# A change to a kernel

A Trainium2 kernel in raw Bass. Each change is traced through the code before it is run; then its result is given, and at the end why.

## The inputs

From the reference program:

~~~python
kernel_name = 'mk_prb_d1_jaxref_r8_0e0523'
~~~

The reference program's inputs, by name, type and shape:

~~~text
L0_attn_x: float32 [32, 256, 128]
L0_attn_Wq: float32 [128, 128]
L0_attn_bq: float32 [128]
L0_attn_Wk: float32 [128, 128]
L0_attn_bk: float32 [128]
L0_attn_Wv: float32 [128, 128]
L0_attn_bv: float32 [128]
L0_attn_Wl: float32 [128, 128]
L0_attn_bl: float32 [128]
L0_attn_Wo: float32 [128, 128]
L0_attn_bo: float32 [128]
L0_ffn_gate_w: float32 [128, 8]
L0_ffn_gate_b: float32 [8]
L0_ffn_w1: float32 [8, 128, 512]
L0_ffn_b1: float32 [8, 512]
L0_ffn_w2: float32 [8, 512, 128]
L0_ffn_b2: float32 [8, 128]
L0_ffn_ln_g: float32 [128]
L0_ffn_ln_b: float32 [128]
~~~

## The kernel

This version passes the check below. Parts that the changes do not touch are left out, as marked.

~~~python
from contextlib import ExitStack
import numpy as np
import concourse.bass as bass
from concourse import mybir
from concourse.alu_op_type import AluOpType as ALU
F32 = mybir.dt.float32
F32R = mybir.dt.float32r
ACT = mybir.ActivationFunctionType
AX = mybir.AxisListType
P = 128
D = 128
SEQ = 256
BLK = 512
T = BLK // P
H = 16
HD = D // H
PL = H // 4
E = 8
FF = 512
FC = FF // P
NCH = E * FC
EPS = 1e-5
TEMP = 0.9
SCALE = 1.0 / float(np.sqrt(HD))
RING = 10
HRING = 4
LAG = 8
PSLOTS = 2
UNITS = H
MAX0 = 11
NORM_AT = 4
WO_AT = 8
MT_AT = 28
DOWN_AT = (-1, -1, -1, 1, 3, 5, 7, 9)
GT_AT = 1
ACCT_AT = 11
def build(nc, x, wq, bq, wk, bk, wv, bv, wl, wlp, bl, blp, wo, bo, gate_w, gate_b, w1, b1t, w2, b2t,
          ln_g, ln_b, out):
    NB = x.shape[0] * x.shape[1] // BLK
    x_blk = x.rearrange("(b s) (p u) d -> b p s (u d)", s=2, u=2)
    out_blk = out.rearrange("(b s) (p u) d -> b p s (u d)", s=2, u=2)
    with ExitStack() as ctx:
        def sb(name, shape, dt=F32):
            return ctx.enter_context(nc.sbuf_tensor(name, shape, dt))
        def ps(name, shape):
            return ctx.enter_context(nc.psum_tensor(name, shape, F32))
        def sem(name):
            return ctx.enter_context(nc.semaphore(name))
        q_dram = nc.dram_tensor("q_dram", [4, 24, PL, BLK], F32).ap()
        k_dram = nc.dram_tensor("k_dram", [4, 24, PL, BLK], F32).ap()
        m_dram = nc.dram_tensor("m_dram", [4, PL, BLK], F32).ap()
        g_dram = nc.dram_tensor("g_dram", [E, BLK], F32).ap()
        o_dram = nc.dram_tensor("o_dram", [4, 16, PL, BLK], F32).ap()
        w1_hi, w1_lo = sb("w1_hi", [P, NCH, P], F32R), sb("w1_lo", [P, NCH, P], F32R)
        w2_hi, w2_lo = sb("w2_hi", [P, NCH, P], F32R), sb("w2_lo", [P, NCH, P], F32R)
        wq_hi, wq_lo = sb("wq_hi", [P, D], F32R), sb("wq_lo", [P, D], F32R)
        wk_hi, wk_lo = sb("wk_hi", [P, D], F32R), sb("wk_lo", [P, D], F32R)
# ... lines 58 to 60 left out
        cols = sb("cols", [P, 4])
# ... lines 62 to 67 left out
        lng_bc = sb("lng_bc", [P, D])
        ident = sb("ident", [P, P])
        gw_raw = sb("gw_raw", [P, E])
        before = sb("before", [P, E, E])
# ... lines 72 to 75 left out
        xn = sb("xn", [P, T, D])
        xT_next = sb("xT_next", [P, 2, BLK], F32R)
        xT = sb("xT", [P, 2, BLK], F32R)
        qf, kf = sb("qf", [P, BLK]), sb("kf", [P, BLK])
        Qs, Ks = sb("Qs", [P, PL, BLK], F32R), sb("Ks", [P, PL, BLK], F32R)
        V1 = sb("V1", [P, T, H, 2 * HD])
        mx = sb("mx", [P, T, H])
        mT = sb("mT", [H, BLK], F32R)
        prob = sb("prob", [P, PSLOTS, 2, BLK])
        o_sb = sb("o_sb", [P, PL, BLK])
        q_hl, k_hl = prob[:, 0].bitcast(F32R), prob[:, 1].bitcast(F32R)
        num, den = sb("num", [P, BLK]), sb("den", [P, BLK])
        xres, base = sb("xres", [P, T, D]), sb("base", [P, T, D])
        z, gexp, gate = sb("z", [P, T, E]), sb("gexp", [P, T, E]), sb("gate", [P, T, E])
# ... lines 90 to 92 left out
        G = sb("G", [P, E, BLK])
        h = sb("h", [P, HRING, BLK])
        h_hi, h_lo = sb("h_hi", [P, RING, BLK], F32R), sb("h_lo", [P, RING, BLK], F32R)
        y_g, accT = sb("y_g", [P, BLK]), sb("accT", [P, BLK])
        stats2, mv2, vare2, rstd2 = sb("stats2", [P, T, 6]), sb("mv2", [P, T, 2]), sb("vare2", [P, T]), sb("rstd2", [P, T])
        fin = sb("fin", [P, T, D])
        up_ps = ps("up_ps", [P, 2, BLK])
        y_ps = ps("y_ps", [P, 2, BLK])
        s_ps = ps("s_ps", [P, 2, 2, BLK])
        a_ps, b_ps = s_ps[:, 1, 0, :], s_ps[:, 1, 1, :]
        accT_ps, xT_ps = y_ps[:, 0, :], y_ps[:, 1, :]
        w_in = sem("w_in")
        stage_in = [sem("stage_in0"), sem("stage_in1")]
        stage_used = sem("stage_used")
# ... lines 107 to 116 left out
        xT_ps_ready = sem("xT_ps_ready")
        xT_step = sem("xT_step")
        qkvg_ps = sem("qkvg_ps")
        qk_out = sem("qk_out")
        qk_split = sem("qk_split")
        v_ready = sem("v_ready")
        z_step = sem("z_step")
        keep_step = sem("keep_step")
        qk_stored = sem("qk_stored")
        qk_loaded = sem("qk_loaded")
        scores_ready = sem("scores_ready")
        max_done = sem("max_done")
        mT_ps_ready = sem("mT_ps_ready")
        mT_ready = sem("mT_ready")
        m_stored = sem("m_stored")
        m_loaded = sem("m_loaded")
        exp_done = sem("exp_done")
        av_done = sem("av_done")
        o_out = sem("o_out")
        o_stored = sem("o_stored")
# ... lines 137 to 139 left out
        base_ready = sem("base_ready")
# ... lines 141 to 149 left out
        lo_done = sem("lo_done")
# ... lines 151 to 153 left out
        ln2_step = sem("ln2_step")
        rstd2_ready = sem("rstd2_ready")
        fin_step = sem("fin_step")
        out_done = sem("out_done")
        W_SMALL = 16 * 18
        LN1, LN2, ZST, KEEP, GST, NORM = 3, 4, 3, 6, 4, 2
        ACC = 2 * E
        def unit(n):
            return n // 4, n % 2 * 2, n // 2 % 2
        def has_max_unit(n):
            return MAX0 <= n < MAX0 + UNITS
# ... lines 165 to 169 left out
        def _(sp):
# ... lines 171 to 177 left out
            sp.dma_start(x_sb[:, :, :].rearrange("p (s u) d -> p s (u d)", s=2), x_blk[0]).then_inc(x_in, 16)
            for n in range(2):
                sp.dma_start(G[:, 4 * n:4 * n + 4, :], halves[n]).then_inc(stage_in[n], 16)
            def block_moves(b, first, x_next):
                s = (lambda v: v) if isinstance(b, int) else sp.snap
                w_split, w_qks, w_max = s(b * 4 + 4), s(b * 96 + 96), s(b + 1)
                w_16, w_prev_max = s(b * 16 + 16), s(b * 2 * UNITS)
                w_olast, w_o4 = s(b * 4 + 4), s(b * 64 + 64)
                w_acc, w_up, w_xt = s(b * ACC), s(b * NCH), s(b * 2 + 2)
                sp.wait_ge(qk_split, w_split)
                for dram, src in ((q_dram, (0, 0, 1)), (k_dram, (0, 1, 0))):
                    t = q_hl if dram is q_dram else k_hl
                    for c in range(3):
                        sp.dma_start(dram[:, 8 * c:8 * c + 8, :, :].rearrange("j r g n -> (r g) j n"),
                                     t[:, src[c], :].bitcast(F32)).then_inc(qk_stored, 16)
                sp.wait_ge(qk_stored, w_qks)
                if not first:
                    sp.wait_ge(scores_ready, w_prev_max)
                for j in range(4):
                    sp.dma_start(Qs[32 * j:32 * j + 24, :, :].bitcast(F32), q_dram[j]).then_inc(qk_loaded, 16)
                    sp.dma_start(Ks[32 * j:32 * j + 24, :, :].bitcast(F32), k_dram[j]).then_inc(qk_loaded, 16)
                sp.wait_ge(mT_ready, w_max)
                sp.dma_start(m_dram.rearrange("j g n -> (j g) n"), mT[:, :].bitcast(F32)).then_inc(m_stored, 16)
                sp.wait_ge(m_stored, w_16)
# ... lines 202 to 213 left out
                if not first:
                    sp.wait_ge(acc_step, w_acc)
                sp.dma_start(G[:, :, :], g_dram.partition_broadcast(P)).then_inc(g_loaded, 16)
                sp.wait_ge(o_out, w_olast)
                for j in range(4):
                    sp.dma_start(o_dram[j], o_sb[32 * j:32 * j + 16, :, :]).then_inc(o_stored, 16)
                sp.wait_ge(o_stored, w_o4)
                sp.dma_start(num[:, :], o_dram[:, 0:8, :, :].rearrange("j r g n -> (r g) j n")).then_inc(o_loaded, 16)
                sp.dma_start(den[:, :], o_dram[:, 8:16, :, :].rearrange("j r g n -> (r g) j n")).then_inc(o_loaded, 16)
            block_moves(0, True, x_blk[1])
            with sp.Fori(0, NB - 2) as i:
                block_moves(i + 1, False, x_blk[2:NB][i])
            block_moves(NB - 1, False, x_blk[NB - 1])
        @block.gpsimd
        def _(pool):
            nc.gpsimd.memset(ident[:, :], 0.0)
# ... lines 230 to 237 left out
            def rstd_of(b):
                pool.wait_ge(ln1_step, b * LN1 + 3)
                nc.gpsimd.tensor_tensor(rstd[:, :], vare[:, :], half[:, :], ALU.pow).then_inc(rstd_ready, 1)
# ... lines 241 to 252 left out
            def rstd2_of(b):
                pool.wait_ge(ln2_step, b * LN2 + 3)
                nc.gpsimd.tensor_tensor(rstd2[:, :], vare2[:, :], half[:, :], ALU.pow).then_inc(rstd2_ready, 1)
            pool.sem_inc(out_done, 16)
            pool.wait_ge(small_ready, 1)
            rstd_of(0)
            residual(0, True)
# ... lines 260 to 264 left out
                        residual(i + 1, False)
                rstd_of(i + 2)
                rstd2_of(i)
            for n in range(NCH):
                low_part(NB - 1, n)
            rstd2_of(NB - 1)
        @block.scalar
        def _(act):
            act.wait_ge(small_ready, 1)
            def take_qk(b):
                act.wait_ge(qkvg_ps, b * 4 + 1)
                nc.scalar.activation(qf[:, :], a_ps[:, :], ACT.Identity, bias=cols[:, 0:1]).then_inc(qk_out, 1)
                act.wait_ge(qkvg_ps, b * 4 + 2)
                nc.scalar.activation(kf[:, :], b_ps[:, :], ACT.Identity, bias=cols[:, 3:4]).then_inc(qk_out, 1)
            def gate_exp(b):
                act.wait_ge(z_step, b * ZST + 2)
                nc.scalar.activation(gexp[:, :, :], z[:, :, :], ACT.Exp, scale=1.0 / TEMP).then_inc(gexp_ready, 1)
            def softmax_exp(b, n):
                act.wait_ge(scores_ready, b * 2 * UNITS + UNITS + n + 1)
                if n >= PSLOTS:
                    act.wait_ge(av_done, b * UNITS + n - PSLOTS + 1)
                nc.scalar.activation(prob[:, n % PSLOTS], s_ps[:, n % 2], ACT.Exp, scale=SCALE).then_inc(exp_done, 1)
            def gelu(b, n):
                act.wait_ge(up_done, b * NCH + n + 1)
                if n >= HRING:
                    act.wait_ge(lo_done, b * NCH + n - HRING + 1)
                nc.scalar.activation(h[:, n % HRING, :], up_ps[:, n % 2, :], ACT.Gelu, bias=b1_sb[:, n:n + 1]).then_inc(gelu_done, 1)
                if n >= RING:
                    act.wait_ge(down_done, b * NCH + n - RING + 1)
                nc.scalar.activation(h_hi[:, n % RING, :], up_ps[:, n % 2, :], ACT.Gelu, bias=b1_sb[:, n:n + 1]).then_inc(gelu_done, 1)
            def softmax_phase(b):
                gate_exp(b)
                for n in range(UNITS):
                    softmax_exp(b, n)
            def store_out(b):
                act.wait_ge(fin_step, b * 2 + 2)
                act.dma_start(out_blk[b], fin[:, :, :].rearrange("p (s u) d -> p s (u d)", s=2)).then_inc(out_done, 16)
            take_qk(0)
            for n in range(2):
                act.wait_ge(stage_used, n + 1)
                act.dma_start(G[:, 4 * n:4 * n + 4, :].rearrange("p a (b c) -> p (a b) c", c=P),
                              halves[2 + n]).then_inc(stage_in[n], 16)
            softmax_phase(0)
            with act.Fori(0, NB - 1) as i:
                for n in range(NCH):
                    gelu(i, n)
                    if n == 1:
                        take_qk(i + 1)
                softmax_phase(i + 1)
                store_out(i)
            for n in range(NCH):
                gelu(NB - 1, n)
            store_out(NB - 1)
            act.wait_ge(out_done, 16 * NB + 16)
        @block.vector
        def _(dve):
            def setup():
                count = [0]
                def step(ins):
                    count[0] += 1
                    ins.then_inc(dve_const, 1)
                def stepped():
                    dve.wait_ge(dve_const, count[0])
                nc.vector.memset(Ks[:, :, :].bitcast(F32), -1.0)
                nc.vector.memset(up_ps[:, :, :], 0.0)
                step(nc.vector.memset(V1[:, :, :, HD:2 * HD], 1.0))
                dve.wait_ge(w_in, W_SMALL)
# ... lines 332 to 371 left out
            def ln1_stats(b):
                dve.wait_ge(x_in, b * 16 + 16)
                norm_stats(b, lambda t: x_sb[:, t, :], stats, mv, vare, ln1_step, LN1)
            def ln1_apply(b):
                dve.wait_ge(rstd_ready, b + 1)
                for t in range(T):
                    last = nc.vector.tensor_scalar(xn[:, t, :], x_sb[:, t, :], mv[:, t, 0:1], rstd[:, t:t + 1],
                                                   ALU.subtract, ALU.mult)
                last.then_inc(xn_ready, 1)
            def take_xT(b, first):
                dve.wait_ge(xT_ps_ready, b + 1)
                if not first:
                    dve.wait_ge(xT_moved, b * 16)
                nc.vector.tensor_copy(xT_next[:, 0, :], xT_ps).then_inc(xT_step, 1)
                dve.wait_ge(xT_step, b * 2 + 1)
                nc.vector.tensor_tensor(xT_next[:, 1, :], xT_ps, xT_next[:, 0, :].bitcast(F32),
                                        ALU.subtract).then_inc(xT_step, 1)
            def split_qk(b):
                for m, (f, hl) in enumerate(((qf, q_hl), (kf, k_hl))):
                    dve.wait_ge(qk_out, b * 2 + m + 1)
                    nc.vector.tensor_copy(hl[:, 0, :], f[:, :]).then_inc(qk_split, 1)
                    dve.wait_ge(qk_split, b * 4 + 2 * m + 1)
                    nc.vector.tensor_tensor(hl[:, 1, :], f[:, :], hl[:, 0, :].bitcast(F32), ALU.subtract).then_inc(qk_split, 1)
            def take_v(b, first):
                dve.wait_ge(qkvg_ps, b * 4 + 3)
                nc.vector.tensor_tensor(V1[:, :, :, 0:HD], a_ps[:, :].rearrange("p (t h d) -> p t h d", t=T, h=H),
                                        v_bias[:, :].rearrange("p (h d) -> p h d", h=H).unsqueeze(1).broadcast_to((P, T, H, HD)),
                                        ALU.add).then_inc(v_ready, 1)
            def take_logits(b):
# ... lines 401 to 429 left out
            def take_mT(b, first):
                dve.wait_ge(mT_ps_ready, b + 1)
                if not first:
                    dve.wait_ge(m_stored, b * 16)
                nc.vector.tensor_copy(mT[:, :], a_ps[0:H, :]).then_inc(mT_ready, 1)
            def gates(b):
                dve.wait_ge(gexp_ready, b + 1)
                nc.vector.tensor_tensor(gexp[:, :, :], gexp[:, :, :], keep[:, :, :], ALU.mult).then_inc(gate_step, 1)
                dve.wait_ge(gate_step, b * GST + 1)
                nc.vector.tensor_reduce(gsum[:, :], gexp[:, :, :], axis=AX.X, op=ALU.add).then_inc(gate_step, 1)
                dve.wait_ge(gate_step, b * GST + 2)
                nc.vector.reciprocal(gsum[:, :], gsum[:, :]).then_inc(gate_step, 1)
                dve.wait_ge(gate_step, b * GST + 3)
                nc.vector.tensor_tensor(gate[:, :, :], gexp[:, :, :], gsum[:, :].unsqueeze(2).broadcast_to((P, T, E)),
                                        ALU.mult).then_inc(gate_step, 1)
            def take_gT(b, first):
                dve.wait_ge(gT_ps_ready, b + 1)
                if not first:
                    dve.wait_ge(g_stored, b * 16)
                nc.vector.tensor_copy(gT[:, :], up_ps[0:E, 1, :]).then_inc(gT_ready, 1)
            def take_o(b, g, first):
                dve.wait_ge(av_done, b * UNITS + 4 * g + 4)
                if g == 0 and not first:
                    dve.wait_ge(o_stored, b * 64)
                nc.vector.tensor_copy(o_sb[:, g, :], up_ps[:, g % 2, :]).then_inc(o_out, 1)
            def attn_norm(b):
                dve.wait_ge(o_loaded, b * 32 + 32)
                nc.vector.reciprocal(den[:, :], den[:, :]).then_inc(norm_step, 1)
                dve.wait_ge(norm_step, b * NORM + 1)
                nc.vector.tensor_tensor(num[:, :], num[:, :], den[:, :], ALU.mult).then_inc(norm_step, 1)
            def attn_add(b):
                dve.wait_ge(wo_ps_ready, b + 1)
                dve.wait_ge(xres_ready, b + 1)
                nc.vector.tensor_tensor(base[:, :, :], b_ps[:, :].rearrange("p (t d) -> p t d", t=T), xres[:, :, :],
                                        ALU.add).then_inc(base_ready, 1)
            def gate_y(b, e):
                if e == 0:
                    dve.wait_ge(g_loaded, b * 16 + 16)
                dve.wait_ge(down_done, b * NCH + FC * (e + 1))
                if e >= 2:
                    dve.wait_ge(acc_step, b * ACC + 2 * e - 1)
                dst = accT[:, :] if e == 0 else y_g[:, :]
                nc.vector.scalar_tensor_tensor(dst, y_ps[:, e % 2, :], b2_sb[:, e:e + 1], G[:, e, :], ALU.add, ALU.mult).then_inc(acc_step, 1)
            def add_y(b, e):
                if e == 0:
                    return
                dve.wait_ge(acc_step, b * ACC + 2 * e)
                nc.vector.tensor_tensor(accT[:, :], accT[:, :], y_g[:, :], ALU.add).then_inc(acc_step, 2 if e == E - 1 else 1)
            def ln2(b):
                dve.wait_ge(accT_ps_ready, b + 1)
                norm_stats(b, lambda t: accT_ps[:, t * D:(t + 1) * D], stats2, mv2, vare2, ln2_step, LN2)
                dve.wait_ge(rstd2_ready, b + 1)
                dve.wait_ge(out_done, b * 16 + 16)
                for t in range(T):
                    last = nc.vector.tensor_scalar(fin[:, t, :], accT_ps[:, t * D:(t + 1) * D], mv2[:, t, 0:1],
                                                   rstd2[:, t:t + 1], ALU.subtract, ALU.mult)
                last.then_inc(ln2_step, 1)
                dve.wait_ge(ln2_step, b * LN2 + 4)
                nc.vector.tensor_tensor(fin[:, :, :], fin[:, :, :], lng_bc[:, :].unsqueeze(1).broadcast_to((P, T, D)),
                                        ALU.mult).then_inc(fin_step, 1)
                dve.wait_ge(fin_step, b * 2 + 1)
                nc.vector.tensor_tensor(fin[:, :, :], fin[:, :, :], base[:, :, :], ALU.add).then_inc(fin_step, 1)
            setup()
            ln1_stats(0)
            ln1_apply(0)
# ... lines 495 to 504 left out
            take_gT(0, True)
            ln1_stats(1)
            ln1_apply(1)
            for g in range(PL):
                take_o(0, g, True)
            take_xT(1, False)
            with dve.Fori(0, NB - 1) as i:
                for n in range(NCH):
                    if n == 2:
                        split_qk(i + 1)
                    if n == 3:
                        take_v(i + 1, False)
                        take_logits(i + 1)
                    if n == NORM_AT:
# ... lines 519 to 529 left out
                gate_y(i, E - 3)
                add_y(i, E - 3)
                gates(i + 1)
                take_gT(i + 1, False)
                gate_y(i, E - 2)
                add_y(i, E - 2)
                take_o(i + 1, 0, False)
                ln1_stats(i + 2)
                ln1_apply(i + 2)
                take_o(i + 1, 1, False)
                gate_y(i, E - 1)
                add_y(i, E - 1)
                take_o(i + 1, 2, False)
                ln2(i)
                take_o(i + 1, 3, False)
                take_xT(i + 2, False)
            last_b = NB - 1
            attn_norm(last_b)
            attn_add(last_b)
            for e in range(E):
                gate_y(last_b, e)
                add_y(last_b, e)
            ln2(last_b)
        @block.tensor
        def _(pe):
            def split_product(dst, w_hi, w_lo, m_hi, m_lo, first=True, last=True):
                nc.tensor.matmul(dst, w_hi, m_hi, start=first, stop=False)
                nc.tensor.matmul(dst, w_lo, m_hi, start=False, stop=False)
                return nc.tensor.matmul(dst, w_hi, m_lo, start=False, stop=last)
# ... lines 559 to 566 left out
                nc.tensor.matmul(b_ps[:, 2 * D:3 * D], base[:, 0, :], xn[:, 3, :], start=True, stop=True)
                nc.tensor.matmul(b_ps[:, 3 * D:3 * D + 1], xres[:, 0, :], cols[:, 1:2], start=True, stop=True).then_inc(setup_pe, 1)
                pe.wait_ge(small_ready, 1)
            def make_xT(b, y_ps_used=None):
                if y_ps_used is not None:
                    pe.wait_ge(*y_ps_used)
                pe.wait_ge(xn_ready, b + 1)
                for t in range(T):
                    last = nc.tensor.transpose(xT_ps[:, t * P:(t + 1) * P], xn[:, t, :], ident[:, :])
                last.then_inc(xT_ps_ready, 1)
            def make_qk(b):
                pe.wait_ge(xT_step, b * 2 + 2)
                split_product(a_ps[:, :], wq_hi[:, :], wq_lo[:, :], xT_next[:, 0, :], xT_next[:, 1, :]).then_inc(qkvg_ps, 1)
                split_product(b_ps[:, :], wk_hi[:, :], wk_lo[:, :], xT_next[:, 0, :], xT_next[:, 1, :]).then_inc(qkvg_ps, 1)
            def make_v_logits(b):
                pe.wait_ge(qk_out, b * 2 + 1)
                for t in range(T):
                    tok = slice(t * P, (t + 1) * P)
                    last = split_product(a_ps[:, tok], xT_next[:, 0, tok], xT_next[:, 1, tok], wv_hi[:, :], wv_lo[:, :])
                last.then_inc(qkvg_ps, 1)
                pe.wait_ge(qk_out, b * 2 + 2)
                for t in range(T):
                    tok = slice(t * P, (t + 1) * P)
                    last = split_product(b_ps[:, t * E:(t + 1) * E], xT_next[:, 0, tok], xT_next[:, 1, tok], gw_hi[:, :], gw_lo[:, :])
                last.then_inc(qkvg_ps, 1)
            def max_scores(b, n, first):
                g, j, s = unit(n)
                if n == 0:
                    pe.wait_ge(qk_loaded, b * 128 + 128)
                if n == 1:
                    pe.wait_ge(v_ready, b + 1)
                    pe.wait_ge(*((z_step, 1) if first else (base_ready, b)))
                if n >= 2:
                    pe.wait_ge(max_done, b * UNITS + n - 1)
                for u in range(2):
# ... lines 602 to 607 left out
            def make_mT(b):
                pe.wait_ge(max_done, b * UNITS + UNITS)
                for t in range(T):
                    last = nc.tensor.transpose(a_ps[0:H, t * P:(t + 1) * P], mx[:, t, :], ident[:, :])
                last.then_inc(mT_ps_ready, 1)
            def soft_scores(b, n):
                g, j, s = unit(n)
# ... lines 615 to 643 left out
            def attn_out(b, b_ps_used):
                pe.wait_ge(norm_step, b * NORM + 2)
                pe.wait_ge(*b_ps_used)
                for t in range(T):
                    last = nc.tensor.matmul(b_ps[:, t * D:(t + 1) * D], num[:, t * P:(t + 1) * P], wo_sb[:, :],
                                            start=True, stop=True)
                last.then_inc(wo_ps_ready, 1)
            def up(b, n):
                if n == 0:
                    pe.wait_ge(xT_moved, b * 16 + 16)
                if n < 2:
                    pe.wait_ge(o_out, b * PL + PL - 1 + n)
                else:
                    pe.wait_ge(gelu_done, b * 2 * NCH + 2 * n - 2)
                split_product(up_ps[:, n % 2, :], w1_hi[:, n, :], w1_lo[:, n, :], xT[:, 0, :], xT[:, 1, :]).then_inc(up_done, 1)
            def down(b, n):
                e, c = n // FC, n % FC
                pe.wait_ge(lo_done, b * NCH + n + 1)
                if c == 0 and e >= 2:
                    pe.wait_ge(acc_step, b * ACC + max(1, 2 * (e - 2)))
                split_product(y_ps[:, e % 2, :], w2_hi[:, n, :], w2_lo[:, n, :], h_hi[:, n % RING, :], h_lo[:, n % RING, :],
                              first=c == 0, last=c == FC - 1).then_inc(down_done, 1)
            def make_accT(b):
                pe.wait_ge(acc_step, b * ACC + ACC)
                for t in range(T):
                    last = nc.tensor.transpose(accT_ps[:, t * D:(t + 1) * D], accT[:, t * P:(t + 1) * P], ident[:, :])
                last.then_inc(accT_ps_ready, 1)
            def softmax_phase(b, former=None):
                def deferred(n):
                    for m, at in enumerate(DOWN_AT):
                        if at == n and former is not None:
                            down(former, NCH - LAG + m)
# ... lines 676 to 684 left out
                    deferred(n)
                    if former is not None and n == ACCT_AT:
                        make_accT(former)
                make_xT(b + 1, None if former is None else (ln2_step, former * LN2 + LN2))
            setup()
            make_xT(0)
            make_qk(0)
            make_v_logits(0)
            for n in range(UNITS):
                max_scores(0, n, True)
            make_mT(0)
            softmax_phase(0)
            pe.wait_ge(stage_used, 4)
            with pe.Fori(0, NB - 1) as i:
                for n in range(NCH):
                    up(i, n)
                    if n == 1:
                        make_qk(i + 1)
                    if n == 3:
                        make_v_logits(i + 1)
                    if n == WO_AT:
                        attn_out(i, (z_step, i * ZST + ZST + 1))
                    if has_max_unit(n):
                        max_scores(i + 1, n - MAX0, False)
                    if n >= LAG:
                        down(i, n - LAG)
                    if n == MT_AT:
                        make_mT(i + 1)
                softmax_phase(i + 1, i)
            attn_out(NB - 1, (exp_done, NB * UNITS))
            for n in range(NCH):
                up(NB - 1, n)
                if n >= LAG:
                    down(NB - 1, n - LAG)
            for n in range(NCH - LAG, NCH):
                down(NB - 1, n)
            make_accT(NB - 1)
def kernel(**inputs):
# ... lines 723 to 742 left out
    for name, v in laid.items():
        v = np.ascontiguousarray(v)
        arrays["in_" + name] = v
        args.append(nc.dram_tensor("in_" + name, v.shape, _mybir.dt.from_np(v.dtype), kind="ExternalInput").ap())
    out = nc.dram_tensor("out", a["L0_attn_x"].shape, _mybir.dt.float32, kind="ExternalOutput").ap()
# ... lines 748 to 751 left out
~~~

## The check

Each version is built for the chip and then run in the instruction-level simulator with its race detector on. The run must end, and the outputs must be finite and agree with the reference within bounds. A version can fail by a data race, a semaphore race, a deadlock, NaN or inf, wrong values, a read of memory that it has not written, or a refusal by the build. The simulator fills memory that was never written with NaN and refuses most reads of bytes that still belong to an earlier tile.

## Change 1, to the kernel above

~~~diff
--- before.py
+++ after.py
@@ -27,13 +27,17 @@
 LAG = 8
 PSLOTS = 2
 UNITS = H
-MAX0 = 11
+MAX0 = 8
 NORM_AT = 4
 WO_AT = 8
 MT_AT = 28
-DOWN_AT = (-1, -1, -1, 1, 3, 5, 7, 9)
+STAGE = 6
+DOWN_AT = (-1, -1, -1, 0, 1, 2, 3, 4)
 GT_AT = 1
-ACCT_AT = 11
+ACCT_AT = 6
+XT_AT = 8
+QK_AT = 11
+UP0_AT = 13
 def build(nc, x, wq, bq, wk, bk, wv, bv, wl, wlp, bl, blp, wo, bo, gate_w, gate_b, w1, b1t, w2, b2t,
           ln_g, ln_b, out):
     NB = x.shape[0] * x.shape[1] // BLK
@@ -46,11 +50,11 @@
             return ctx.enter_context(nc.psum_tensor(name, shape, F32))
         def sem(name):
             return ctx.enter_context(nc.semaphore(name))
-        q_dram = nc.dram_tensor("q_dram", [4, 24, PL, BLK], F32).ap()
-        k_dram = nc.dram_tensor("k_dram", [4, 24, PL, BLK], F32).ap()
+        q_dram = nc.dram_tensor("q_dram", [4, 32, PL, BLK], F32).ap()
+        k_dram = nc.dram_tensor("k_dram", [4, 32, PL, BLK], F32).ap()
         m_dram = nc.dram_tensor("m_dram", [4, PL, BLK], F32).ap()
         g_dram = nc.dram_tensor("g_dram", [E, BLK], F32).ap()
-        o_dram = nc.dram_tensor("o_dram", [4, 16, PL, BLK], F32).ap()
+        o_dram = nc.dram_tensor("o_dram", [4, 32, PL, BLK], F32).ap()
         w1_hi, w1_lo = sb("w1_hi", [P, NCH, P], F32R), sb("w1_lo", [P, NCH, P], F32R)
         w2_hi, w2_lo = sb("w2_hi", [P, NCH, P], F32R), sb("w2_lo", [P, NCH, P], F32R)
         wq_hi, wq_lo = sb("wq_hi", [P, D], F32R), sb("wq_lo", [P, D], F32R)
@@ -76,14 +80,12 @@
         xn = sb("xn", [P, T, D])
         xT_next = sb("xT_next", [P, 2, BLK], F32R)
         xT = sb("xT", [P, 2, BLK], F32R)
-        qf, kf = sb("qf", [P, BLK]), sb("kf", [P, BLK])
         Qs, Ks = sb("Qs", [P, PL, BLK], F32R), sb("Ks", [P, PL, BLK], F32R)
         V1 = sb("V1", [P, T, H, 2 * HD])
         mx = sb("mx", [P, T, H])
         mT = sb("mT", [H, BLK], F32R)
         prob = sb("prob", [P, PSLOTS, 2, BLK])
         o_sb = sb("o_sb", [P, PL, BLK])
-        q_hl, k_hl = prob[:, 0].bitcast(F32R), prob[:, 1].bitcast(F32R)
         num, den = sb("num", [P, BLK]), sb("den", [P, BLK])
         xres, base = sb("xres", [P, T, D]), sb("base", [P, T, D])
         z, gexp, gate = sb("z", [P, T, E]), sb("gexp", [P, T, E]), sb("gate", [P, T, E])
@@ -93,14 +95,15 @@
         G = sb("G", [P, E, BLK])
         h = sb("h", [P, HRING, BLK])
         h_hi, h_lo = sb("h_hi", [P, RING, BLK], F32R), sb("h_lo", [P, RING, BLK], F32R)
+        q_hl, k_hl = h_hi[:, STAGE:STAGE + 2, :], h_hi[:, STAGE + 2:STAGE + 4, :]
         y_g, accT = sb("y_g", [P, BLK]), sb("accT", [P, BLK])
         stats2, mv2, vare2, rstd2 = sb("stats2", [P, T, 6]), sb("mv2", [P, T, 2]), sb("vare2", [P, T]), sb("rstd2", [P, T])
         fin = sb("fin", [P, T, D])
         up_ps = ps("up_ps", [P, 2, BLK])
         y_ps = ps("y_ps", [P, 2, BLK])
         s_ps = ps("s_ps", [P, 2, 2, BLK])
-        a_ps, b_ps = s_ps[:, 1, 0, :], s_ps[:, 1, 1, :]
-        accT_ps, xT_ps = y_ps[:, 0, :], y_ps[:, 1, :]
+        a_ps, b_ps = y_ps[:, 0, :], y_ps[:, 1, :]
+        mT_ps = s_ps[0:H, 0, 0, :]
         w_in = sem("w_in")
         stage_in = [sem("stage_in0"), sem("stage_in1")]
         stage_used = sem("stage_used")
@@ -117,7 +120,8 @@
         xT_ps_ready = sem("xT_ps_ready")
         xT_step = sem("xT_step")
         qkvg_ps = sem("qkvg_ps")
-        qk_out = sem("qk_out")
+        strips_set = sem("strips_set")
+        strips_stored = sem("strips_stored")
         qk_split = sem("qk_split")
         v_ready = sem("v_ready")
         z_step = sem("z_step")
@@ -178,24 +182,20 @@
             sp.dma_start(x_sb[:, :, :].rearrange("p (s u) d -> p s (u d)", s=2), x_blk[0]).then_inc(x_in, 16)
             for n in range(2):
                 sp.dma_start(G[:, 4 * n:4 * n + 4, :], halves[n]).then_inc(stage_in[n], 16)
-            def block_moves(b, first, x_next):
-                s = (lambda v: v) if isinstance(b, int) else sp.snap
-                w_split, w_qks, w_max = s(b * 4 + 4), s(b * 96 + 96), s(b + 1)
-                w_16, w_prev_max = s(b * 16 + 16), s(b * 2 * UNITS)
-                w_olast, w_o4 = s(b * 4 + 4), s(b * 64 + 64)
-                w_acc, w_up, w_xt = s(b * ACC), s(b * NCH), s(b * 2 + 2)
-                sp.wait_ge(qk_split, w_split)
-                for dram, src in ((q_dram, (0, 0, 1)), (k_dram, (0, 1, 0))):
-                    t = q_hl if dram is q_dram else k_hl
+            def store_qk():
+                for dram, t, src in ((q_dram, q_hl, (0, 0, 1)), (k_dram, k_hl, (0, 1, 0))):
                     for c in range(3):
                         sp.dma_start(dram[:, 8 * c:8 * c + 8, :, :].rearrange("j r g n -> (r g) j n"),
                                      t[:, src[c], :].bitcast(F32)).then_inc(qk_stored, 16)
-                sp.wait_ge(qk_stored, w_qks)
-                if not first:
-                    sp.wait_ge(scores_ready, w_prev_max)
-                for j in range(4):
-                    sp.dma_start(Qs[32 * j:32 * j + 24, :, :].bitcast(F32), q_dram[j]).then_inc(qk_loaded, 16)
-                    sp.dma_start(Ks[32 * j:32 * j + 24, :, :].bitcast(F32), k_dram[j]).then_inc(qk_loaded, 16)
+            def load_qk():
+                sp.dma_start(Qs[:, :, :].bitcast(F32), q_dram.rearrange("j r g n -> (j r) g n")).then_inc(qk_loaded, 16)
+                sp.dma_start(Ks[:, :, :].bitcast(F32), k_dram.rearrange("j r g n -> (j r) g n")).then_inc(qk_loaded, 16)
+            def block_moves(b, x_next, first=False, last=False):
+                s = (lambda v: v) if isinstance(b, int) else sp.snap
+                w_split, w_qks, w_max = s(b * 4 + 8), s(b * 96 + 192), s(b + 1)
+                w_16, w_scores = s(b * 16 + 16), s(b * 2 * UNITS + 2 * UNITS)
+                w_olast = s(b * 4 + 4)
+                w_acc, w_up, w_xt = s(b * ACC), s(b * NCH), s(b * 2 + 2)
                 sp.wait_ge(mT_ready, w_max)
                 sp.dma_start(m_dram.rearrange("j g n -> (j g) n"), mT[:, :].bitcast(F32)).then_inc(m_stored, 16)
                 sp.wait_ge(m_stored, w_16)
@@ -214,16 +214,30 @@
                 if not first:
                     sp.wait_ge(acc_step, w_acc)
                 sp.dma_start(G[:, :, :], g_dram.partition_broadcast(P)).then_inc(g_loaded, 16)
+                if not last:
+                    sp.wait_ge(qk_split, w_split)
+                    store_qk()
                 sp.wait_ge(o_out, w_olast)
-                for j in range(4):
-                    sp.dma_start(o_dram[j], o_sb[32 * j:32 * j + 16, :, :]).then_inc(o_stored, 16)
-                sp.wait_ge(o_stored, w_o4)
+                sp.dma_start(o_dram.rearrange("j r g n -> (j r) g n"), o_sb[:, :, :]).then_inc(o_stored, 16)
+                if not last:
+                    sp.wait_ge(qk_stored, w_qks)
+                    sp.wait_ge(scores_ready, w_scores)
+                    load_qk()
+                sp.wait_ge(o_stored, w_16)
                 sp.dma_start(num[:, :], o_dram[:, 0:8, :, :].rearrange("j r g n -> (r g) j n")).then_inc(o_loaded, 16)
                 sp.dma_start(den[:, :], o_dram[:, 8:16, :, :].rearrange("j r g n -> (r g) j n")).then_inc(o_loaded, 16)
-            block_moves(0, True, x_blk[1])
+            sp.wait_ge(strips_set, 1)
+            sp.dma_start(q_dram.rearrange("j r g n -> (j r) g n"), Ks[:, :, :].bitcast(F32)).then_inc(strips_stored, 16)
+            sp.dma_start(k_dram.rearrange("j r g n -> (j r) g n"), Ks[:, :, :].bitcast(F32)).then_inc(strips_stored, 16)
+            sp.wait_ge(strips_stored, 32)
+            sp.wait_ge(qk_split, 4)
+            store_qk()
+            sp.wait_ge(qk_stored, 96)
+            load_qk()
+            block_moves(0, x_blk[1], first=True)
             with sp.Fori(0, NB - 2) as i:
-                block_moves(i + 1, False, x_blk[2:NB][i])
-            block_moves(NB - 1, False, x_blk[NB - 1])
+                block_moves(i + 1, x_blk[2:NB][i])
+            block_moves(NB - 1, x_blk[NB - 1], last=True)
         @block.gpsimd
         def _(pool):
             nc.gpsimd.memset(ident[:, :], 0.0)
@@ -253,6 +267,12 @@
             def rstd2_of(b):
                 pool.wait_ge(ln2_step, b * LN2 + 3)
                 nc.gpsimd.tensor_tensor(rstd2[:, :], vare2[:, :], half[:, :], ALU.pow).then_inc(rstd2_ready, 1)
+            def result(b):
+                pool.wait_ge(ln2_step, b * LN2 + 4)
+                nc.gpsimd.tensor_tensor(fin[:, :, :], fin[:, :, :], lng_bc[:, :].unsqueeze(1).broadcast_to((P, T, D)),
+                                        ALU.mult).then_inc(fin_step, 1)
+                pool.wait_ge(fin_step, b * 2 + 1)
+                nc.gpsimd.tensor_tensor(fin[:, :, :], fin[:, :, :], base[:, :, :], ALU.add).then_inc(fin_step, 1)
             pool.sem_inc(out_done, 16)
             pool.wait_ge(small_ready, 1)
             rstd_of(0)
@@ -265,17 +285,14 @@
                         residual(i + 1, False)
                 rstd_of(i + 2)
                 rstd2_of(i)
+                result(i)
             for n in range(NCH):
                 low_part(NB - 1, n)
             rstd2_of(NB - 1)
+            result(NB - 1)
         @block.scalar
         def _(act):
             act.wait_ge(small_ready, 1)
-            def take_qk(b):
-                act.wait_ge(qkvg_ps, b * 4 + 1)
-                nc.scalar.activation(qf[:, :], a_ps[:, :], ACT.Identity, bias=cols[:, 0:1]).then_inc(qk_out, 1)
-                act.wait_ge(qkvg_ps, b * 4 + 2)
-                nc.scalar.activation(kf[:, :], b_ps[:, :], ACT.Identity, bias=cols[:, 3:4]).then_inc(qk_out, 1)
             def gate_exp(b):
                 act.wait_ge(z_step, b * ZST + 2)
                 nc.scalar.activation(gexp[:, :, :], z[:, :, :], ACT.Exp, scale=1.0 / TEMP).then_inc(gexp_ready, 1)
@@ -284,11 +301,13 @@
                 if n >= PSLOTS:
                     act.wait_ge(av_done, b * UNITS + n - PSLOTS + 1)
                 nc.scalar.activation(prob[:, n % PSLOTS], s_ps[:, n % 2], ACT.Exp, scale=SCALE).then_inc(exp_done, 1)
-            def gelu(b, n):
+            def gelu(b, n, stage_free):
                 act.wait_ge(up_done, b * NCH + n + 1)
                 if n >= HRING:
                     act.wait_ge(lo_done, b * NCH + n - HRING + 1)
                 nc.scalar.activation(h[:, n % HRING, :], up_ps[:, n % 2, :], ACT.Gelu, bias=b1_sb[:, n:n + 1]).then_inc(gelu_done, 1)
+                if n == STAGE:
+                    act.wait_ge(*stage_free)
                 if n >= RING:
                     act.wait_ge(down_done, b * NCH + n - RING + 1)
                 nc.scalar.activation(h_hi[:, n % RING, :], up_ps[:, n % 2, :], ACT.Gelu, bias=b1_sb[:, n:n + 1]).then_inc(gelu_done, 1)
@@ -299,7 +318,6 @@
             def store_out(b):
                 act.wait_ge(fin_step, b * 2 + 2)
                 act.dma_start(out_blk[b], fin[:, :, :].rearrange("p (s u) d -> p s (u d)", s=2)).then_inc(out_done, 16)
-            take_qk(0)
             for n in range(2):
                 act.wait_ge(stage_used, n + 1)
                 act.dma_start(G[:, 4 * n:4 * n + 4, :].rearrange("p a (b c) -> p (a b) c", c=P),
@@ -307,13 +325,11 @@
             softmax_phase(0)
             with act.Fori(0, NB - 1) as i:
                 for n in range(NCH):
-                    gelu(i, n)
-                    if n == 1:
-                        take_qk(i + 1)
+                    gelu(i, n, (qk_stored, i * 96 + 192))
                 softmax_phase(i + 1)
                 store_out(i)
             for n in range(NCH):
-                gelu(NB - 1, n)
+                gelu(NB - 1, n, (qk_split, NB * 4 + 4))
             store_out(NB - 1)
             act.wait_ge(out_done, 16 * NB + 16)
         @block.vector
@@ -325,7 +341,7 @@
                     ins.then_inc(dve_const, 1)
                 def stepped():
                     dve.wait_ge(dve_const, count[0])
-                nc.vector.memset(Ks[:, :, :].bitcast(F32), -1.0)
+                nc.vector.memset(Ks[:, :, :].bitcast(F32), -1.0).then_inc(strips_set, 1)
                 nc.vector.memset(up_ps[:, :, :], 0.0)
                 step(nc.vector.memset(V1[:, :, :, HD:2 * HD], 1.0))
                 dve.wait_ge(w_in, W_SMALL)
@@ -382,19 +398,20 @@
                 dve.wait_ge(xT_ps_ready, b + 1)
                 if not first:
                     dve.wait_ge(xT_moved, b * 16)
-                nc.vector.tensor_copy(xT_next[:, 0, :], xT_ps).then_inc(xT_step, 1)
+                nc.vector.tensor_copy(xT_next[:, 0, :], b_ps).then_inc(xT_step, 1)
                 dve.wait_ge(xT_step, b * 2 + 1)
-                nc.vector.tensor_tensor(xT_next[:, 1, :], xT_ps, xT_next[:, 0, :].bitcast(F32),
+                nc.vector.tensor_tensor(xT_next[:, 1, :], b_ps, xT_next[:, 0, :].bitcast(F32),
                                         ALU.subtract).then_inc(xT_step, 1)
             def split_qk(b):
-                for m, (f, hl) in enumerate(((qf, q_hl), (kf, k_hl))):
-                    dve.wait_ge(qk_out, b * 2 + m + 1)
-                    nc.vector.tensor_copy(hl[:, 0, :], f[:, :]).then_inc(qk_split, 1)
+                for m, (ps_, bias, hl) in enumerate(((a_ps, cols[:, 0:1], q_hl), (b_ps, cols[:, 3:4], k_hl))):
+                    dve.wait_ge(qkvg_ps, b * 4 + m + 1)
+                    nc.vector.tensor_scalar(hl[:, 0, :], ps_, bias, None, ALU.add).then_inc(qk_split, 1)
                     dve.wait_ge(qk_split, b * 4 + 2 * m + 1)
-                    nc.vector.tensor_tensor(hl[:, 1, :], f[:, :], hl[:, 0, :].bitcast(F32), ALU.subtract).then_inc(qk_split, 1)
+                    nc.vector.scalar_tensor_tensor(hl[:, 1, :], ps_, bias, hl[:, 0, :].bitcast(F32), ALU.add,
+                                                   ALU.subtract).then_inc(qk_split, 1)
             def take_v(b, first):
                 dve.wait_ge(qkvg_ps, b * 4 + 3)
-                nc.vector.tensor_tensor(V1[:, :, :, 0:HD], a_ps[:, :].rearrange("p (t h d) -> p t h d", t=T, h=H),
+                nc.vector.tensor_tensor(V1[:, :, :, 0:HD], a_ps.rearrange("p (t h d) -> p t h d", t=T, h=H),
                                         v_bias[:, :].rearrange("p (h d) -> p h d", h=H).unsqueeze(1).broadcast_to((P, T, H, HD)),
                                         ALU.add).then_inc(v_ready, 1)
             def take_logits(b):
@@ -431,7 +448,7 @@
                 dve.wait_ge(mT_ps_ready, b + 1)
                 if not first:
                     dve.wait_ge(m_stored, b * 16)
-                nc.vector.tensor_copy(mT[:, :], a_ps[0:H, :]).then_inc(mT_ready, 1)
+                nc.vector.tensor_copy(mT[:, :], mT_ps).then_inc(mT_ready, 1)
             def gates(b):
                 dve.wait_ge(gexp_ready, b + 1)
                 nc.vector.tensor_tensor(gexp[:, :, :], gexp[:, :, :], keep[:, :, :], ALU.mult).then_inc(gate_step, 1)
@@ -450,7 +467,7 @@
             def take_o(b, g, first):
                 dve.wait_ge(av_done, b * UNITS + 4 * g + 4)
                 if g == 0 and not first:
-                    dve.wait_ge(o_stored, b * 64)
+                    dve.wait_ge(o_stored, b * 16)
                 nc.vector.tensor_copy(o_sb[:, g, :], up_ps[:, g % 2, :]).then_inc(o_out, 1)
             def attn_norm(b):
                 dve.wait_ge(o_loaded, b * 32 + 32)
@@ -460,7 +477,8 @@
             def attn_add(b):
                 dve.wait_ge(wo_ps_ready, b + 1)
                 dve.wait_ge(xres_ready, b + 1)
-                nc.vector.tensor_tensor(base[:, :, :], b_ps[:, :].rearrange("p (t d) -> p t d", t=T), xres[:, :, :],
+                dve.wait_ge(lo_done, b * NCH + 1)
+                nc.vector.tensor_tensor(base[:, :, :], b_ps.rearrange("p (t d) -> p t d", t=T), xres[:, :, :],
                                         ALU.add).then_inc(base_ready, 1)
             def gate_y(b, e):
                 if e == 0:
@@ -475,20 +493,16 @@
                     return
                 dve.wait_ge(acc_step, b * ACC + 2 * e)
                 nc.vector.tensor_tensor(accT[:, :], accT[:, :], y_g[:, :], ALU.add).then_inc(acc_step, 2 if e == E - 1 else 1)
-            def ln2(b):
+            def ln2_stats(b):
                 dve.wait_ge(accT_ps_ready, b + 1)
-                norm_stats(b, lambda t: accT_ps[:, t * D:(t + 1) * D], stats2, mv2, vare2, ln2_step, LN2)
+                norm_stats(b, lambda t: a_ps[:, t * D:(t + 1) * D], stats2, mv2, vare2, ln2_step, LN2)
+            def ln2_apply(b):
                 dve.wait_ge(rstd2_ready, b + 1)
                 dve.wait_ge(out_done, b * 16 + 16)
                 for t in range(T):
-                    last = nc.vector.tensor_scalar(fin[:, t, :], accT_ps[:, t * D:(t + 1) * D], mv2[:, t, 0:1],
+                    last = nc.vector.tensor_scalar(fin[:, t, :], a_ps[:, t * D:(t + 1) * D], mv2[:, t, 0:1],
                                                    rstd2[:, t:t + 1], ALU.subtract, ALU.mult)
                 last.then_inc(ln2_step, 1)
-                dve.wait_ge(ln2_step, b * LN2 + 4)
-                nc.vector.tensor_tensor(fin[:, :, :], fin[:, :, :], lng_bc[:, :].unsqueeze(1).broadcast_to((P, T, D)),
-                                        ALU.mult).then_inc(fin_step, 1)
-                dve.wait_ge(fin_step, b * 2 + 1)
-                nc.vector.tensor_tensor(fin[:, :, :], fin[:, :, :], base[:, :, :], ALU.add).then_inc(fin_step, 1)
             setup()
             ln1_stats(0)
             ln1_apply(0)
@@ -505,14 +519,15 @@
             take_gT(0, True)
             ln1_stats(1)
             ln1_apply(1)
-            for g in range(PL):
-                take_o(0, g, True)
+            take_o(0, 0, True)
+            take_o(0, 1, True)
             take_xT(1, False)
+            take_o(0, 2, True)
+            split_qk(1)
+            take_o(0, 3, True)
             with dve.Fori(0, NB - 1) as i:
                 for n in range(NCH):
-                    if n == 2:
-                        split_qk(i + 1)
-                    if n == 3:
+                    if n == 1:
                         take_v(i + 1, False)
                         take_logits(i + 1)
                     if n == NORM_AT:
@@ -530,26 +545,29 @@
                 gate_y(i, E - 3)
                 add_y(i, E - 3)
                 gates(i + 1)
-                take_gT(i + 1, False)
                 gate_y(i, E - 2)
                 add_y(i, E - 2)
+                take_gT(i + 1, False)
+                ln1_stats(i + 2)
                 take_o(i + 1, 0, False)
-                ln1_stats(i + 2)
-                ln1_apply(i + 2)
-                take_o(i + 1, 1, False)
                 gate_y(i, E - 1)
                 add_y(i, E - 1)
+                ln1_apply(i + 2)
+                ln2_stats(i)
+                take_o(i + 1, 1, False)
+                ln2_apply(i)
+                take_xT(i + 2, False)
                 take_o(i + 1, 2, False)
-                ln2(i)
+                split_qk(i + 2)
                 take_o(i + 1, 3, False)
-                take_xT(i + 2, False)
             last_b = NB - 1
             attn_norm(last_b)
             attn_add(last_b)
             for e in range(E):
                 gate_y(last_b, e)
                 add_y(last_b, e)
-            ln2(last_b)
+            ln2_stats(last_b)
+            ln2_apply(last_b)
         @block.tensor
         def _(pe):
             def split_product(dst, w_hi, w_lo, m_hi, m_lo, first=True, last=True):
@@ -567,35 +585,34 @@
                 nc.tensor.matmul(b_ps[:, 2 * D:3 * D], base[:, 0, :], xn[:, 3, :], start=True, stop=True)
                 nc.tensor.matmul(b_ps[:, 3 * D:3 * D + 1], xres[:, 0, :], cols[:, 1:2], start=True, stop=True).then_inc(setup_pe, 1)
                 pe.wait_ge(small_ready, 1)
-            def make_xT(b, y_ps_used=None):
-                if y_ps_used is not None:
-                    pe.wait_ge(*y_ps_used)
+            def make_xT(b, b_ps_used=None):
+                if b_ps_used is not None:
+                    pe.wait_ge(*b_ps_used)
                 pe.wait_ge(xn_ready, b + 1)
                 for t in range(T):
-                    last = nc.tensor.transpose(xT_ps[:, t * P:(t + 1) * P], xn[:, t, :], ident[:, :])
+                    last = nc.tensor.transpose(b_ps[:, t * P:(t + 1) * P], xn[:, t, :], ident[:, :])
                 last.then_inc(xT_ps_ready, 1)
-            def make_qk(b):
+            def make_qk(b, a_ps_used=None):
                 pe.wait_ge(xT_step, b * 2 + 2)
-                split_product(a_ps[:, :], wq_hi[:, :], wq_lo[:, :], xT_next[:, 0, :], xT_next[:, 1, :]).then_inc(qkvg_ps, 1)
-                split_product(b_ps[:, :], wk_hi[:, :], wk_lo[:, :], xT_next[:, 0, :], xT_next[:, 1, :]).then_inc(qkvg_ps, 1)
+                if a_ps_used is not None:
+                    pe.wait_ge(*a_ps_used)
+                split_product(a_ps, wq_hi[:, :], wq_lo[:, :], xT_next[:, 0, :], xT_next[:, 1, :]).then_inc(qkvg_ps, 1)
+                split_product(b_ps, wk_hi[:, :], wk_lo[:, :], xT_next[:, 0, :], xT_next[:, 1, :]).then_inc(qkvg_ps, 1)
             def make_v_logits(b):
-                pe.wait_ge(qk_out, b * 2 + 1)
+                pe.wait_ge(qk_split, b * 4 + 2)
                 for t in range(T):
                     tok = slice(t * P, (t + 1) * P)
                     last = split_product(a_ps[:, tok], xT_next[:, 0, tok], xT_next[:, 1, tok], wv_hi[:, :], wv_lo[:, :])
                 last.then_inc(qkvg_ps, 1)
-                pe.wait_ge(qk_out, b * 2 + 2)
+                pe.wait_ge(qk_split, b * 4 + 4)
                 for t in range(T):
                     tok = slice(t * P, (t + 1) * P)
                     last = split_product(b_ps[:, t * E:(t + 1) * E], xT_next[:, 0, tok], xT_next[:, 1, tok], gw_hi[:, :], gw_lo[:, :])
                 last.then_inc(qkvg_ps, 1)
-            def max_scores(b, n, first):
+            def max_scores(b, n):
                 g, j, s = unit(n)
                 if n == 0:
-                    pe.wait_ge(qk_loaded, b * 128 + 128)
-                if n == 1:
-                    pe.wait_ge(v_ready, b + 1)
-                    pe.wait_ge(*((z_step, 1) if first else (base_ready, b)))
+                    pe.wait_ge(qk_loaded, b * 32 + 32)
                 if n >= 2:
                     pe.wait_ge(max_done, b * UNITS + n - 1)
                 for u in range(2):
@@ -608,7 +625,7 @@
             def make_mT(b):
                 pe.wait_ge(max_done, b * UNITS + UNITS)
                 for t in range(T):
-                    last = nc.tensor.transpose(a_ps[0:H, t * P:(t + 1) * P], mx[:, t, :], ident[:, :])
+                    last = nc.tensor.transpose(mT_ps[:, t * P:(t + 1) * P], mx[:, t, :], ident[:, :])
                 last.then_inc(mT_ps_ready, 1)
             def soft_scores(b, n):
                 g, j, s = unit(n)
@@ -656,9 +673,13 @@
                 else:
                     pe.wait_ge(gelu_done, b * 2 * NCH + 2 * n - 2)
                 split_product(up_ps[:, n % 2, :], w1_hi[:, n, :], w1_lo[:, n, :], xT[:, 0, :], xT[:, 1, :]).then_inc(up_done, 1)
-            def down(b, n):
+            def down(b, n, a_ps_used=None):
                 e, c = n // FC, n % FC
                 pe.wait_ge(lo_done, b * NCH + n + 1)
+                if n == 0:
+                    pe.wait_ge(*a_ps_used)
+                if c == 0 and e == 1:
+                    pe.wait_ge(base_ready, b + 1)
                 if c == 0 and e >= 2:
                     pe.wait_ge(acc_step, b * ACC + max(1, 2 * (e - 2)))
                 split_product(y_ps[:, e % 2, :], w2_hi[:, n, :], w2_lo[:, n, :], h_hi[:, n % RING, :], h_lo[:, n % RING, :],
@@ -666,7 +687,7 @@
             def make_accT(b):
                 pe.wait_ge(acc_step, b * ACC + ACC)
                 for t in range(T):
-                    last = nc.tensor.transpose(accT_ps[:, t * D:(t + 1) * D], accT[:, t * P:(t + 1) * P], ident[:, :])
+                    last = nc.tensor.transpose(a_ps[:, t * D:(t + 1) * D], accT[:, t * P:(t + 1) * P], ident[:, :])
                 last.then_inc(accT_ps_ready, 1)
             def softmax_phase(b, former=None):
                 def deferred(n):
@@ -685,37 +706,44 @@
                     deferred(n)
                     if former is not None and n == ACCT_AT:
                         make_accT(former)
-                make_xT(b + 1, None if former is None else (ln2_step, former * LN2 + LN2))
+                    if n == XT_AT:
+                        make_xT(b + 1, (z_step, 1) if former is None else None)
+                    if n == QK_AT:
+                        make_qk(b + 1, (v_ready, 1) if former is None else (ln2_step, former * LN2 + LN2))
+                    if n == UP0_AT:
+                        if former is None:
+                            pe.wait_ge(stage_used, 4)
+                        up(b, 0)
             setup()
             make_xT(0)
             make_qk(0)
             make_v_logits(0)
             for n in range(UNITS):
-                max_scores(0, n, True)
+                max_scores(0, n)
             make_mT(0)
             softmax_phase(0)
-            pe.wait_ge(stage_used, 4)
             with pe.Fori(0, NB - 1) as i:
                 for n in range(NCH):
-                    up(i, n)
+                    if n > 0:
+                        up(i, n)
                     if n == 1:
-                        make_qk(i + 1)
-                    if n == 3:
                         make_v_logits(i + 1)
+                    if has_max_unit(n):
+                        max_scores(i + 1, n - MAX0)
+                    if n >= LAG:
+                        down(i, n - LAG, (v_ready, i + 2))
                     if n == WO_AT:
                         attn_out(i, (z_step, i * ZST + ZST + 1))
-                    if has_max_unit(n):
-                        max_scores(i + 1, n - MAX0, False)
-                    if n >= LAG:
-                        down(i, n - LAG)
                     if n == MT_AT:
                         make_mT(i + 1)
                 softmax_phase(i + 1, i)
-            attn_out(NB - 1, (exp_done, NB * UNITS))
             for n in range(NCH):
-                up(NB - 1, n)
+                if n > 0:
+                    up(NB - 1, n)
+                if n == WO_AT:
+                    attn_out(NB - 1, (qk_split, NB * 4 + 4))
                 if n >= LAG:
-                    down(NB - 1, n - LAG)
+                    down(NB - 1, n - LAG, (qk_split, NB * 4 + 2))
             for n in range(NCH - LAG, NCH):
                 down(NB - 1, n)
             make_accT(NB - 1)
~~~

### Trace

1. Hunks, in order.
- Constants: `MAX0 = 8`, `DOWN_AT` ends at 4, `ACCT_AT = 6`; new `STAGE`, `XT_AT`, `QK_AT`, `UP0_AT`.
- `q_dram`, `k_dram`, `o_dram` grow to 32 rows per strip.
- `qf`, `kf` go; `q_hl`, `k_hl` move from `prob` to `h_hi` slots 6..9.
- `a_ps`, `b_ps` become the two `y_ps` banks; `mT_ps` is in `s_ps[0:H, 0, 0, :]`.
- `qk_out` goes; `strips_set` and `strips_stored` come.
- SP: `store_qk`, `load_qk`, whole-tensor DMAs, the q/k moves for block b+1 inside `block_moves(b)`.
- Pool gains `result`; ACT loses `take_qk` and gains `stage_free`.
- DVE: `split_qk` reads PSUM; `ln2` is split; order changes.
- PE: new waits in `make_xT`, `make_qk`, `down`; `up(b, 0)` inside softmax.

2. DRAM strips. SP waits `strips_set` 1, copies all of `Ks` (-1) into both tensors, and waits `strips_stored` 32 before `store_qk()`. Rows 24..31 are thus written before the first `load_qk`, and the stores into rows 0..23 follow them. The wait also protects `Ks` from `load_qk`. Each `store_qk` is six DMAs, 96 counts: 96 for block 0, `w_qks` 192 in `block_moves(0)`, b*96+192 later. `load_qk` is two DMAs; `max_scores` waits b*32+32. The counts agree.

3. Can `load_qk` for b+1 overwrite `Qs` too early, or be overtaken by the m row load? It waits `scores_ready` b*32+32, meaning 16 max and 16 soft units of block b. The lines placing m are left out in `block_moves`. The next m store waits `mT_ready`, which follows `max_done`, which follows `qk_loaded`. That chain orders the whole-row load before the later m load. `store_qk` for b+1 follows the same `mT_ready` wait, so `load_qk` of b has finished reading the DRAM.

4. Staging in `h_hi` slots 6..9. In block i those slots are last used by units 26..29. `deferred` issues down 26 at -1, 27 at 0, 28 at 1, 29 at 2, and 31 at 4. `make_qk` is at 11 on the same PE queue, where the Trainium skill (TensorE) says matmuls complete in program order. `split_qk` waits `qkvg_ps`, so all those reads are over; each down had waited `lo_done`.
ACT then writes slot 6 again at unit 6 of the next block, behind `(qk_stored, i * 96 + 192)`. For i=0 that is 192, blocks 0 and 1 stored; for i=1, 288. The last block waits `(qk_split, NB * 4 + 4)`, the extra split of block NB, which is never stored. Does `split_qk(1)` overwrite block 0's staging under a DMA? `make_qk(1)` follows `max_scores(0)`, behind `qk_loaded`, behind `qk_stored` 96. Closed.

5. The new DVE operands: `tensor_scalar` with PSUM input, an SBUF [P,1] bias and one op; `scalar_tensor_tensor` with one PSUM and one SBUF tensor. One PSUM tensor each is legal, and the bias is the same `cols` column ACT used. (x+bias)-hi is the low part. The wait `b * 4 + 2 * m + 1` separates the two ops.

6. Bank y0 (`a_ps`) over one iteration: down e=6 writes it and `gate_y` 6 reads it. `make_accT` waits `acc_step` b*16+16; `ln2_stats` and `ln2_apply` read it. `make_qk` waits `ln2_step` former*4+4, with LN2 = 4 including `last.then_inc(ln2_step, 1)`. `split_qk` reads it; `make_v_logits` waits b*4+2. `take_v` reads it, and `down(i, 0)` waits `(v_ready, i + 2)`. For the first trip `(v_ready, 1)` stands in `make_qk(1)`; in the tail, `NB * 4 + 2`. No gap.

7. Bank y1 (`b_ps`): down e=7, read by `gate_y` 7. `make_xT` at 8 has `None`, but `make_accT` at 6 already waited for the last `add_y`. `make_qk` waits `xT_step` b*2+2, after both DVE reads. Logits wait `qk_split` b*4+4; `attn_out` waits `z_step` i*3+4. `down` with e=1 waits `base_ready` b+1. The first `make_xT(1)` waits `z_step` 1; how `take_logits` steps is left out. The setup products in `b_ps` precede `make_xT(0)`, which waits `xn_ready`, a later DVE increment than the setup reads.

8. `mT_ps` shares a bank with score slot 0. `make_mT` waits all `max_done`. The first soft score into that bank needs m, which passes through `mT_ready`; the printed SP chain starts at `sp.wait_ge(mT_ready, w_max)`, although the wait in `soft_scores` is left out. `max_scores(i+1, 0)` at n=8 follows `up(i, 8)`, whose gelu wait is behind all exponentials on ACT's FIFO queue.

9. `up(b, 0)` at 13 writes `up_ps` bank 0 while group 3 accumulates in bank 1. Its `o_out` wait is b*4+3, so group 2 is copied. That copy follows `take_xT` on DVE and precedes `split_qk`. `xT_moved` b*16+16 covers xT. Weights in the first trip are covered by `pe.wait_ge(stage_used, 4)`. The loops skip n=0, so `up_done` stays 32 per block.

10. Is there a cycle? DVE: `gate_y` 6 (down 27 at 0), `take_gT` (1), `take_o` 0, `gate_y` 7 (down 31 at 4), `ln2_stats` (6), `take_o` 1, `ln2_apply`, `take_xT` (8), `take_o` 2, `split_qk` (11), `take_o` 3. PE at 6 needs unit 3 weighed, at 11 unit 7, at 13 unit 11. The slack is two or three units; the exact place of `weigh` in `softmax_phase` is left out. SP's `qk_split` wait needs only position 11, and `up(b, 0)` needs the xT move. ACT's wait at unit 6 needs stores already enabled by then. PE's `down(i, 4)` at n=12 needs `attn_add`, fed by `attn_out` at 8.

11. Pool `result`. `fin` is multiplied after `ln2_step` b*4+4, and added after `fin_step` b*2+1, a real wait between Pool operations. All operands are SBUF. `base` could be overwritten by `attn_add(b+1)`; `dve.wait_ge(lo_done, b * NCH + 1)` makes it wait for a Pool instruction issued after `result`. The Trainium skill warns that Pool cores are not ordered mutually, but each core works in order and completion joins all eight. `fin` reuse waits `out_done`.

12. `o_dram`: one 16-count DMA; the `take_o` wait b*16 and the store wait b*16+16 agree. Rows 16..31 of `o_sb` come from `up_ps`, zeroed at setup and later rewritten with finite values. `num` and `den` read only rows 0..15. SBUF shrinks by 4 KiB per partition.

13. No fault follows from the printed lines. The riskiest new access is the DVE staging write into `h_hi` slots 6..9, closed by `qkvg_ps` behind the downs and by `act.wait_ge(*stage_free)`. The residual risk is the position of `weigh` against the PE waits at 6, 11 and 13. The forecast is that it passes.

Verdict before the run: it passes the check (chance of passing: 80 in 100).

### Result

The version passed the check.

## Why change 1 passed

A near version deadlocked:

~~~text
DeadlockException: Deadlock detected!
simulate(): machine quiescent with 42 timeline(s) still parked — deadlock:
  core 0 I-150: parked on SemWait { wait: SyncWait { sync_type: semaphore, id: 150, ant_name: Some("acc_step"), wait_mode: sem_ge_reg, wait_value: None, wait_reg: Some("SP_tmp_127") }, receive_overhead_ns: 0 }
  core 0 I-1535: parked on SemWait { wait: SyncWait { sync_type: semaphore, id: 134, ant_name: Some("o_stored"), wait_mode: sem_ge_reg, wait_value: None, wait_reg: Some("DVE_tmp_1532") }, receive_overhead_ns: 7 }
[cut]
~~~

From that version to this one:

~~~diff
--- before.py
+++ after.py
@@ -468,5 +468,5 @@
                 dve.wait_ge(av_done, b * UNITS + 4 * g + 4)
                 if g == 0 and not first:
-                    dve.wait_ge(o_stored, b * 64)
+                    dve.wait_ge(o_stored, b * 16)
                 nc.vector.tensor_copy(o_sb[:, g, :], up_ps[:, g % 2, :]).then_inc(o_out, 1)
             def attn_norm(b):
~~~

The case turns on a count taken from the code. The four per-strip stores of `o_sb` became one DMA with `then_inc(o_stored, 16)`, so each block adds 16 where it used to add 64. Every wait on that semaphore had to be rescaled. SP's wait uses `w_16`, and `take_o` uses `dve.wait_ge(o_stored, b * 16)`. For block 1 that is 16, exactly what block 0's store supplies before `o_sb` is overwritten.

The near version kept `b * 64`. In `take_o(1, 0, False)` DVE asks for 64 while only 16 has arrived. Block 1's store waits for `o_out` of that same block, so no more can come. This fits the parked entry on `o_stored` with a DVE register.

DVE issues that copy before `gate_y(i, E - 1)` and `add_y(i, E - 1)`. By then `acc_step` holds 13 for block 0: seven gates and six adds. SP's `sp.wait_ge(acc_step, w_acc)` for block 1 needs 16, which is likely the other parked entry shown.

The bank handovers in `y_ps` and the staging in `h_hi` are closed by waits, among them those on `ln2_step`, `v_ready`, `base_ready` and `stage_free`.

The trace in hindsight. The forecast was right. Step 12 decided it: one 16-count DMA, with "the `take_o` wait b*16 and the store wait b*16+16", both correct on recount.

Step 10 is false in "The slack is two or three units". Position 6 needs unit 3, position 11 needs unit 7 and position 13 needs unit 11, so the slack is three, four and two. The conclusion stands.

Steps 3, 7, 8, 10 and 11 leaned on left-out lines: the m load, `take_logits`, `soft_scores`, `weigh` and `low_part`. The pass settles the doubt in step 10 about `weigh` for the simulated run; it settles nothing about the chip.

To carry over. When several DMAs are merged into one, recount the semaphore's increments per block and check every wait on it, on all engines, against the new total.
